# A change to a kernel

A Trainium2 kernel in raw Bass. Each change is traced through the code before it is run; then its result is given, and at the end why.

## The inputs

From the reference program:

~~~python
kernel_name = 'mk_dlrm_tower_d1_rec_r8_207e86'
~~~

The reference program's inputs, by name, type and shape:

~~~text
r_dense_features: float32 [512, 128]
ids: int32 [512, 26]
tbl_0: float32 [12500, 128]
tbl_1: float32 [125000, 128]
tbl_2: float32 [12500, 128]
tbl_3: float32 [12500, 128]
tbl_4: float32 [1250, 128]
tbl_5: float32 [1000, 128]
tbl_6: float32 [1000, 128]
tbl_7: float32 [1250, 128]
tbl_8: float32 [1000, 128]
tbl_9: float32 [1250, 128]
tbl_10: float32 [1000, 128]
tbl_11: float32 [1250, 128]
tbl_12: float32 [12500, 128]
tbl_13: float32 [12500, 128]
tbl_14: float32 [1000, 128]
tbl_15: float32 [1250, 128]
tbl_16: float32 [1000, 128]
tbl_17: float32 [1250, 128]
tbl_18: float32 [1000, 128]
tbl_19: float32 [1000, 128]
tbl_20: float32 [1000, 128]
tbl_21: float32 [1250, 128]
tbl_22: float32 [1000, 128]
tbl_23: float32 [12500, 128]
tbl_24: float32 [1000, 128]
tbl_25: float32 [1250, 128]
W_top1: float32 [607, 512]
b_top1: float32 [512]
W_top2: float32 [512, 256]
b_top2: float32 [256]
W_top3: float32 [256, 1]
~~~

## The kernel

This version passes the check below.

~~~python
import concourse.bass as bass
from concourse import mybir
from contextlib import ExitStack
SELECTED = [5, 6, 8, 10, 14, 16, 18, 19, 20]
ROWS_SELECTED = 1000
TABLES = 26
GATHERED = [f for f in range(TABLES) if f not in SELECTED]
FEATURES = TABLES + 1
SLOT_FEATURES = [0] + [1 + f for f in GATHERED + SELECTED]
SHIFTS = (FEATURES + 1) // 2
P = 128
STRIPS = 4
def pair_places():
    seen, places = set(), []
    for slot in range(FEATURES):
        for shift in range(1, SHIFTS + 1):
            a, b = divmod(slot * FEATURES + slot + shift, FEATURES)
            if a >= FEATURES or (min(a, b), max(a, b)) in seen:
                places.append(None)
                continue
            seen.add((min(a, b), max(a, b)))
            low, high = sorted((SLOT_FEATURES[a], SLOT_FEATURES[b]))
            places.append(low * FEATURES - low * (low + 1) // 2 + high - low - 1)
    assert len(seen) == FEATURES * (FEATURES - 1) // 2
    return places
def build_tower(nc, dense_t, ids_gather, ids_select, tables, table_rows, w1_dense, w1_pairs, b1_cols,
                w2_rows, b2_cols, w3_cols, out):
    fp32 = mybir.dt.float32
    fp32r = mybir.dt.float32r
    int32 = mybir.dt.int32
    ALU = mybir.AluOpType
    ACT = mybir.ActivationFunctionType
    D, B = dense_t.shape
    H1 = w1_dense.shape[2]
    H2 = w2_rows.shape[2]
    M1, M2 = H1 // P, H2 // P
    CHUNKS = B // P
    COLS = P // STRIPS
    FOUR = STRIPS * FEATURES
    BLOCKS = 3
    PER_BLOCK = FEATURES // BLOCKS
    PAIR_P = PER_BLOCK * SHIFTS
    SQUARE = FEATURES + 1
    NG, NS = len(GATHERED), len(SELECTED)
    KS = table_rows.shape[2]
    GROUPS = -(-NG // 4)
    SIZES = [4] * (GROUPS - 3) + [NG - 4 * (GROUPS - 2) - 2, 4, 2]
    STARTS = [sum(SIZES[:g]) for g in range(GROUPS)]
    FILLS, FILL_COLS = 4, 8
    HALF_COLS = FILL_COLS // 2
    turns = [(c, g) for c in range(CHUNKS) for g in range(GROUPS)]
    index_of = {cg: n for n, cg in enumerate(turns)}
    FIRST_GRAM = 2 * GROUPS
    BEFORE_LAYER1 = 3
    assert GROUPS == BEFORE_LAYER1 + 2
    turned_by = [i if i < NS - 2 else FIRST_GRAM - 2 * (NS - 1 - i) for i in range(NS)]
    assert turned_by == sorted(turned_by)
    WARM_UP = 12
    RAW = 3
    ctx = ExitStack()
    with ctx:
        def sb(name, shape, dt=fp32):
            return ctx.enter_context(nc.sbuf_tensor(name, shape, dt))
        def pb(name, shape):
            return ctx.enter_context(nc.psum_tensor(name, shape, fp32))
        def sem(name):
            return ctx.enter_context(nc.semaphore(name))
        ids = sb("ids", [P, CHUNKS * NG], int32)
        ids_rep = sb("ids_rep", [P, RAW, B], int32)
        row_int = sb("row_int", [P, KS], int32)
        row_id = sb("row_id", [P, KS])
        minus_row_id = sb("minus_row_id", [P, KS])
        select = [sb(f"select{i}", [P, KS, B], fp32r) for i in range(2)]
        table = sb("table", [P, RAW, KS, D])
        table_hi = [sb(f"table_hi{i}", [P, KS, D], fp32r) for i in range(2)]
        table_lo = [sb(f"table_lo{i}", [P, KS, D], fp32r) for i in range(2)]
        rows = sb("rows", [P, 2, NG, D])
        feats = sb("feats", [D, B, FEATURES])
        dense = sb("dense", [D, B])
        products = sb("products", [FOUR, 2, FOUR, COLS])
        zeros = sb("zeros", [P, B], mybir.dt.bfloat16)
        distance = sb("distance", [P, B])
        pair_rows = sb("pair_rows", [PAIR_P, BLOCKS, P])
        ident = sb("ident", [P, P])
        w1d = sb("w1d", [D, 2, H1])
        w1d_sum = sb("w1d_sum", [D, H1])
        w1p = sb("w1p", [PAIR_P, BLOCKS, H1])
        w2 = sb("w2", [P, M1, H2])
        w3 = sb("w3", [P, M2])
        b1 = sb("b1", [P, M1])
        b2 = sb("b2", [P, M2])
        h1 = sb("h1", [P, M1, P])
        h2 = sb("h2", [P, M2, P])
        y = sb("y", [1, B])
        scratch = nc.dram_tensor("pairs_scratch", (SQUARE, FEATURES, P), fp32, kind="Internal").ap()
        turned = [pb(f"turned{i}", [D, 4, P]) for i in range(2)]
        gram = [pb(f"gram{i}", [P, FILL_COLS, P]) for i in range(2)]
        mlp = [pb(f"mlp{i}", [P, 4, P]) for i in range(2)]
        mlp_of = [mlp if c < CHUNKS - 1 else turned for c in range(CHUNKS)]
        looked_up = [gram[i // 2][:, 4 * (i % 2):4 * (i % 2) + 4, :].rearrange("p k n -> p (k n)")
                     for i in range(4)]
        ids_in = sem("ids_in")
        dense_in = sem("dense_in")
        ids_rep_in = [sem(f"ids_rep_in{i}") for i in range(RAW)]
        table_in = [sem(f"table_in{i}") for i in range(RAW)]
        w1d_in = sem("w1d_in")
        w1p_in = sem("w1p_in")
        w2_in = sem("w2_in")
        small_in = sem("small_in")
        ident_done = sem("ident_done")
        row_int_done = sem("row_int_done")
        row_id_done = sem("row_id_done")
        zeros_done = sem("zeros_done")
        zeros_out = sem("zeros_out")
        w1_summed = sem("w1_summed")
        gathered = [[sem(f"gathered{half}_{n}") for n in range(NG)] for half in range(2)]
        hi_done = sem("hi_done")
        lo_done = sem("lo_done")
        select_done = sem("select_done")
        distance_done = sem("distance_done")
        select_act = sem("select_act")
        table_used = sem("table_used")
        table_placed = sem("table_placed")
        group_turned = sem("group_turned")
        placed_act = sem("placed_act")
        placed_dve = sem("placed_dve")
        dense_placed = sem("dense_placed")
        fill_done = sem("fill_done")
        kept_act = sem("kept_act")
        kept_dve = sem("kept_dve")
        pairs_out = sem("pairs_out")
        pairs_in = [sem(f"pairs_in{j}") for j in range(BLOCKS)]
        last_strip_out = sem("last_strip_out")
        last_block_in = sem("last_block_in")
        layer1_done = sem("layer1_done")
        h1_act = sem("h1_act")
        h1_dve = sem("h1_dve")
        layer2_done = sem("layer2_done")
        h2_act = sem("h2_act")
        h2_dve = sem("h2_dve")
        layer3_done = sem("layer3_done")
        y_done = sem("y_done")
        out_stored = sem("out_stored")
        block = ctx.enter_context(nc.Block())
        def store_strip(engine, c, strip):
            own = slice(FEATURES * strip, FEATURES * (strip + 1))
            return engine.dma_start(scratch[0:FEATURES, :, strip * COLS:(strip + 1) * COLS],
                                    products[own, c % 2, own, :])
        def load_block(engine, j):
            source = bass.AP(scratch.tensor, (PER_BLOCK * j * (FEATURES + 1) + 1) * P,
                             [[(FEATURES + 1) * P, PER_BLOCK], [P, SHIFTS], [1, P]])
            return engine.dma_start(pair_rows[:, j, :], source)
        def keep_half(engine_copy, c, n, half):
            at = n * FILL_COLS + half * HALF_COLS
            return engine_copy(products[:, c % 2, :, at:at + HALF_COLS].rearrange("p q t -> p t q"),
                               gram[n % 2][0:FOUR, half * HALF_COLS:(half + 1) * HALF_COLS, 0:FOUR])
        def group_to_feats(engine_copy, n):
            c, g = turns[n]
            lo, size = STARTS[g] + 1, SIZES[g]
            return engine_copy(feats[:, c * P:(c + 1) * P, lo:lo + size].rearrange("d b f -> d f b"),
                               turned[n % 2][:, 0:size, :])
        def on_vector(n):
            return n >= FIRST_GRAM and n % 2 == 1
        def wait_placed(engine, n):
            engine.wait_ge(placed_act, sum(not on_vector(i) for i in range(n + 1)))
            if any(on_vector(i) for i in range(n + 1)):
                engine.wait_ge(placed_dve, sum(on_vector(i) for i in range(n + 1)))
        @block.sync
        def _(sp):
            sp.dma_start(ids[:, :], ids_gather).then_inc(ids_in, 16)
            for i in range(NS):
                everywhere = ids_select[i:i + 1, :].broadcast_to([P, B])
                if i >= RAW:
                    sp.wait_ge(lo_done, i - RAW + 1)
                    sp.wait_ge(select_done, (KS - 1) * (i - RAW + 1))
                    sp.wait_ge(select_act, i - RAW + 1)
                sp.dma_start(ids_rep[:, i % RAW, :], everywhere).then_inc(ids_rep_in[i % RAW], 16)
                sp.dma_start(table[:, i % RAW, :, :], table_rows[i]).then_inc(table_in[i % RAW], 16)
                if i == RAW:
                    sp.dma_start(dense[:, :], dense_t).then_inc(dense_in, 16)
            sp.dma_start(w1p[:, :, :], w1_pairs).then_inc(w1p_in, 16)
            sp.dma_start(w1d[:, :, :], w1_dense).then_inc(w1d_in, 16)
            sp.dma_start(w2[:, :, :], w2_rows).then_inc(w2_in, 16)
            sp.dma_start(b1[:, :], b1_cols).then_inc(small_in, 16)
            sp.dma_start(b2[:, :], b2_cols).then_inc(small_in, 16)
            sp.dma_start(w3[:, :], w3_cols).then_inc(small_in, 16)
            sp.wait_ge(zeros_done, 1)
            sp.dma_start(scratch[FEATURES, 0:SHIFTS, :],
                         zeros[0:SHIFTS, 0:2 * P].bitcast(fp32)).then_inc(zeros_out, 16)
            sp.wait_ge(zeros_out, 16)
            for c in range(CHUNKS):
                last = c == CHUNKS - 1
                if c >= 1:
                    for j in range(BLOCKS):
                        sp.wait_ge(pairs_in[j], 16 * c)
                sp.wait_ge(kept_act, FILLS * (c + 1))
                sp.wait_ge(kept_dve, FILLS * (c + 1))
                for strip in range(STRIPS - last):
                    store_strip(sp, c, strip).then_inc(pairs_out, 16)
                if c >= 1:
                    sp.wait_ge(layer1_done, 2 * c)
                sp.wait_ge(pairs_out, 16 * (STRIPS * (c + 1) - last))
                if last:
                    sp.wait_ge(last_strip_out, 16)
                for j in range(BLOCKS - last):
                    load_block(sp, j).then_inc(pairs_in[j], 16)
            sp.wait_ge(y_done, CHUNKS)
            sp.dma_start(out, y[:, :]).then_inc(out_stored, 16)
            sp.wait_ge(out_stored, 16)
        @block.gpsimd
        def _(pool):
            pool.iota(row_int[:, :], [[1, KS]], base=0, channel_multiplier=KS).then_inc(row_int_done, 1)
            pool.memset(ident[:, :], 0.0).then_inc(ident_done, 1)
            pool.wait_ge(ident_done, 1)
            pool.affine_select(out=ident[:, :], in_=ident[:, :], compare_op=ALU.not_equal, fill=1.0,
                               base=0, pattern=[[-1, P]], channel_multiplier=1).then_inc(ident_done, 1)
            pool.wait_ge(ids_in, 16)
            for c in range(CHUNKS):
                for n in range(NG):
                    if c >= 2 and n in STARTS:
                        pool.wait_ge(group_turned, index_of[c - 2, STARTS.index(n)] + 1)
                    col = c * NG + n
                    pool.indirect_dma_start(
                        rows[:, c % 2, n, :], None, tables[GATHERED[n]],
                        bass.IndirectOffsetOnAxis(ids[:, col:col + 1], 0)).then_inc(gathered[c % 2][n], 16)
            for j in range(BLOCKS):
                pool.wait_ge(pairs_in[j], 16 * (CHUNKS - 1))
            pool.wait_ge(kept_act, FILLS * CHUNKS)
            pool.wait_ge(kept_dve, FILLS * CHUNKS)
            store_strip(pool, CHUNKS - 1, STRIPS - 1).then_inc(last_strip_out, 16)
            pool.wait_ge(layer1_done, 2 * (CHUNKS - 1))
            pool.wait_ge(pairs_out, 16 * (STRIPS * CHUNKS - 1))
            pool.wait_ge(last_strip_out, 16)
            load_block(pool, BLOCKS - 1).then_inc(last_block_in, 16)
        @block.scalar
        def _(act):
            def split(i):
                act.wait_ge(table_in[i % RAW], 16 * (i // RAW + 1))
                if i >= 2:
                    act.wait_ge(table_used, i - 1)
                nc.scalar.copy(table_hi[i % 2][:, :, :], table[:, i % RAW, :, :]).then_inc(hi_done, 1)
            def select_last(i):
                act.wait_ge(ids_rep_in[i % RAW], 16 * (i // RAW + 1))
                if i >= 1:
                    act.wait_ge(select_act, i)
                nc.scalar.activation(distance[:, :], ids_rep[:, i % RAW, :], ACT.Abs,
                                     bias=minus_row_id[:, KS - 1:KS]).then_inc(distance_done, 1)
                act.wait_ge(distance_done, i + 1)
                nc.scalar.activation(select[i % 2][:, KS - 1, :], distance[:, :], ACT.Relu, bias=1.0,
                                     scale=-1.0).then_inc(select_act, 1)
            def place_dense():
                act.wait_ge(dense_in, 16)
                for c in range(CHUNKS):
                    now = slice(c * P, (c + 1) * P)
                    op = nc.scalar.copy(feats[:, now, 0].rearrange("d (t s) -> d t s", s=STRIPS),
                                        dense[:, now].rearrange("d (s t) -> d t s", s=STRIPS))
                op.then_inc(dense_placed, 1)
            def place_table(i):
                act.wait_ge(table_used, i + 1)
                nc.scalar.copy(feats[:, :, 1 + NG + i], looked_up[i % 4]).then_inc(table_placed, 1)
            def place_group(n):
                act.wait_ge(group_turned, n + 1)
                group_to_feats(nc.scalar.copy, n).then_inc(placed_act, 1)
            def keep(c):
                for n in range(FILLS):
                    act.wait_ge(fill_done, FILLS * c + n + 1)
                    if n == 0 and c >= 2:
                        act.wait_ge(pairs_out, 16 * STRIPS * (c - 1))
                    keep_half(nc.scalar.copy, c, n, 0).then_inc(kept_act, 1)
            def activate1(c):
                act.wait_ge(layer1_done, 2 * c + 1)
                for m in range(M1 // 2):
                    nc.scalar.activation(h1[:, m, :], mlp_of[c][0][:, m, :], ACT.Relu,
                                         bias=b1[:, m:m + 1]).then_inc(h1_act, 1)
            def activate2(c):
                act.wait_ge(layer2_done, 2 * c + 1)
                nc.scalar.activation(h2[:, 0, :], mlp[0][:, 0, :], ACT.Relu, bias=b2[:, 0:1]).then_inc(h2_act, 1)
            def keep_y(c):
                act.wait_ge(layer3_done, c + 1)
                nc.scalar.copy(y[0:1, c * P:(c + 1) * P], mlp[0][0:1, 0, :]).then_inc(y_done, 1)
            split(0)
            act.wait_ge(row_id_done, 2)
            select_last(0)
            split(1)
            select_last(1)
            for i in range(NS):
                place_table(i)
                if i + 2 < NS:
                    split(i + 2)
                for n in range(turned_by[i - 1] if i else 0, turned_by[i]):
                    place_group(n)
                if i + 2 < NS:
                    select_last(i + 2)
                if i == 4:
                    place_dense()
            keep(0)
            keep(1)
            act.wait_ge(small_in, 48)
            for c in range(2, CHUNKS):
                for g in range(GROUPS):
                    if g == BEFORE_LAYER1:
                        activate1(c - 2)
                    if g == BEFORE_LAYER1 + 1:
                        activate2(c - 2)
                    if not on_vector(index_of[c, g]):
                        place_group(index_of[c, g])
                keep_y(c - 2)
                keep(c)
            for c in range(CHUNKS - 2, CHUNKS):
                activate1(c)
                activate2(c)
                keep_y(c)
        @block.vector
        def _(dve):
            def make_select(i):
                dve.wait_ge(ids_rep_in[i % RAW], 16 * (i // RAW + 1))
                if i >= 2:
                    dve.wait_ge(table_used, i - 1)
                for k in range(KS - 1):
                    nc.vector.tensor_scalar(select[i % 2][:, k, :], ids_rep[:, i % RAW, :], row_id[:, k:k + 1],
                                            None, ALU.is_equal).then_inc(select_done, 1)
            def split(i):
                dve.wait_ge(hi_done, i + 1)
                nc.vector.tensor_tensor(table_lo[i % 2][:, :, :], table[:, i % RAW, :, :],
                                        table_hi[i % 2][:, :, :].bitcast(fp32), ALU.subtract).then_inc(lo_done, 1)
            def keep(c):
                for n in range(FILLS):
                    dve.wait_ge(fill_done, FILLS * c + n + 1)
                    if n == 0 and c >= 2:
                        dve.wait_ge(pairs_out, 16 * STRIPS * (c - 1))
                    keep_half(nc.vector.tensor_copy, c, n, 1).then_inc(kept_dve, 1)
            def place_group(n):
                dve.wait_ge(group_turned, n + 1)
                group_to_feats(nc.vector.tensor_copy, n).then_inc(placed_dve, 1)
            def rectify1(c):
                dve.wait_ge(layer1_done, 2 * c + 2)
                for m in range(M1 // 2, M1):
                    nc.vector.tensor_scalar(h1[:, m, :], mlp_of[c][1][:, m - M1 // 2, :], b1[:, m:m + 1], 0.0,
                                            ALU.add, ALU.max).then_inc(h1_dve, 1)
            def rectify2(c):
                dve.wait_ge(layer2_done, 2 * c + 2)
                nc.vector.tensor_scalar(h2[:, 1, :], mlp[1][:, 0, :], b2[:, 1:2], 0.0,
                                        ALU.add, ALU.max).then_inc(h2_dve, 1)
            nc.vector.memset(zeros[:, :], 0.0).then_inc(zeros_done, 1)
            dve.wait_ge(row_int_done, 1)
            nc.vector.tensor_copy(row_id[:, :], row_int[:, :]).then_inc(row_id_done, 1)
            nc.vector.tensor_scalar(minus_row_id[:, :], row_int[:, :], -1.0, None, ALU.mult).then_inc(row_id_done, 1)
            dve.wait_ge(row_id_done, 1)
            for i in range(NS):
                make_select(i)
                split(i)
            dve.wait_ge(w1d_in, 16)
            nc.vector.tensor_tensor(w1d_sum[:, :], w1d[:, 0, :], w1d[:, 1, :], ALU.add).then_inc(w1_summed, 1)
            keep(0)
            keep(1)
            dve.wait_ge(small_in, 48)
            for c in range(2, CHUNKS):
                for g in range(GROUPS):
                    if g == BEFORE_LAYER1:
                        rectify1(c - 2)
                    if g == BEFORE_LAYER1 + 1:
                        rectify2(c - 2)
                    if on_vector(index_of[c, g]):
                        place_group(index_of[c, g])
                keep(c)
            for c in range(CHUNKS - 2, CHUNKS):
                rectify1(c)
                rectify2(c)
        @block.tensor
        def _(pe):
            def look_up(i):
                pe.wait_ge(hi_done, i + 1)
                if i >= 4:
                    pe.wait_ge(table_placed, i - 3)
                for k in range(KS):
                    if k < KS - 1:
                        pe.wait_ge(select_done, (KS - 1) * i + k + 1)
                    else:
                        pe.wait_ge(select_act, i + 1)
                    nc.tensor.matmul(looked_up[i % 4], table_hi[i % 2][:, k, :], select[i % 2][:, k, :],
                                     start=(k == 0), stop=False)
                pe.wait_ge(lo_done, i + 1)
                for k in range(KS):
                    op = nc.tensor.matmul(looked_up[i % 4], table_lo[i % 2][:, k, :], select[i % 2][:, k, :],
                                          start=False, stop=(k == KS - 1))
                op.then_inc(table_used, 1)
            def turn(n):
                c, g = turns[n]
                if n >= 2:
                    wait_placed(pe, n - 2)
                for i in range(SIZES[g]):
                    pe.wait_ge(gathered[c % 2][STARTS[g] + i], 16 * (c // 2 + 1))
                    op = nc.tensor.transpose(turned[n % 2][:, i, :], rows[:, c % 2, STARTS[g] + i, :], ident[:, :])
                op.then_inc(group_turned, 1)
            def grams(c):
                wait_placed(pe, GROUPS * (c + 1) - 1)
                if c == 0:
                    pe.wait_ge(table_placed, NS)
                    pe.wait_ge(dense_placed, 1)
                for n in range(FILLS):
                    if FILLS * c + n >= 2:
                        pe.wait_ge(kept_act, FILLS * c + n - 1)
                        pe.wait_ge(kept_dve, FILLS * c + n - 1)
                    for k in range(FILL_COLS):
                        at = c * P + (n * FILL_COLS + k) * STRIPS
                        four = feats[:, at:at + STRIPS, :].rearrange("d s f -> d (s f)")
                        op = nc.tensor.matmul(gram[n % 2][0:FOUR, k, 0:FOUR], four, four, start=True, stop=True)
                    op.then_inc(fill_done, 1)
            def layer1(c, blocks):
                for k in blocks:
                    if k == 0:
                        if c == 0:
                            pe.wait_ge(w1_summed, 1)
                            pe.wait_ge(w1p_in, 16)
                            pe.wait_ge(w2_in, 16)
                            pe.wait_ge(small_in, 48)
                        elif c < CHUNKS - 1:
                            pe.wait_ge(y_done, c)
                        weights, moving = w1d_sum[:, :], dense[:, c * P:(c + 1) * P]
                    else:
                        if k == BLOCKS and c == CHUNKS - 1:
                            pe.wait_ge(last_block_in, 16)
                        else:
                            pe.wait_ge(pairs_in[k - 1], 16 * (c + 1))
                        weights, moving = w1p[:, k - 1, :], pair_rows[:, k - 1, :]
                    for m in range(M1):
                        op = nc.tensor.matmul(mlp_of[c][m // 2][:, m % 2, :], weights[:, m * P:(m + 1) * P], moving,
                                              start=(k == 0 and m % 2 == 0), stop=(k == BLOCKS),
                                              skip_group_check=True)
                        if k == BLOCKS and m % 2:
                            op.then_inc(layer1_done, 1)
            def layer2(c):
                HALF = M1 // 2
                if c == CHUNKS - 1:
                    pe.wait_ge(y_done, c)
                else:
                    pe.wait_ge(h1_act, HALF * (c + 1))
                for m in range(M2):
                    for k in range(M1):
                        if m == 0:
                            pe.wait_ge(h1_act if k < HALF else h1_dve, HALF * c + k % HALF + 1)
                        op = nc.tensor.matmul(mlp[m][:, 0, :], w2[:, k, m * P:(m + 1) * P], h1[:, k, :],
                                              start=(k == 0), stop=(k == M1 - 1))
                    op.then_inc(layer2_done, 1)
            def layer3(c):
                for k in range(M2):
                    pe.wait_ge(h2_act if k == 0 else h2_dve, c + 1)
                    op = nc.tensor.matmul(mlp[0][0:1, 0, :], w3[:, k:k + 1], h2[:, k, :],
                                          start=(k == 0), stop=(k == M2 - 1))
                op.then_inc(layer3_done, 1)
            pe.wait_ge(zeros_done, 1)
            for _ in range(WARM_UP):
                nc.tensor.matmul(mlp[1][:, :, :].rearrange("p m n -> p (m n)"), zeros[:, 0:P], zeros[:, :],
                                 start=True, stop=True)
            pe.wait_ge(ident_done, 2)
            for i in range(NS):
                look_up(i)
                for n in range(turned_by[i - 1] if i else 0, turned_by[i]):
                    turn(n)
            grams(0)
            grams(1)
            for c in range(2, CHUNKS):
                groups = [index_of[c, g] for g in range(GROUPS)]
                for n in groups[:BEFORE_LAYER1 - 1]:
                    turn(n)
                layer1(c - 2, [0])
                turn(groups[BEFORE_LAYER1 - 1])
                layer1(c - 2, range(1, BLOCKS + 1))
                turn(groups[BEFORE_LAYER1])
                layer2(c - 2)
                turn(groups[BEFORE_LAYER1 + 1])
                layer3(c - 2)
                grams(c)
            layer1(CHUNKS - 2, range(BLOCKS + 1))
            layer1(CHUNKS - 1, [0])
            layer2(CHUNKS - 2)
            layer3(CHUNKS - 2)
            layer1(CHUNKS - 1, range(1, BLOCKS + 1))
            layer2(CHUNKS - 1)
            layer3(CHUNKS - 1)
def kernel(**inputs):
    import numpy as np
    import concourse.bacc as bacc
    from concourse import mybir
    from concourse.bass_utils import run_bass_kernel_spmd
    w1 = np.asarray(inputs["W_top1"])
    w2 = np.asarray(inputs["W_top2"])
    x = np.asarray(inputs["r_dense_features"])
    ids = np.asarray(inputs["ids"])
    batch, d = x.shape
    n_pairs = FEATURES * (FEATURES - 1) // 2
    h1, h2 = w2.shape
    w1_places = np.stack([np.zeros_like(w1[0]) if row is None else w1[d + row] for row in pair_places()])
    ids_cts = ids.reshape(batch // P, STRIPS, P // STRIPS, TABLES).transpose(0, 2, 1, 3)
    ks = -(-ROWS_SELECTED // P)
    table_rows = np.stack([
        np.concatenate([np.asarray(inputs[f"tbl_{f}"]), np.zeros((ks * P - ROWS_SELECTED, d), np.float32)])
        for f in SELECTED]).reshape(len(SELECTED), P, ks, d)
    arrays = {
        "dense_t": x.T,
        "ids_gather": ids_cts[..., GATHERED].reshape(batch // P, P, -1).transpose(1, 0, 2).reshape(P, -1),
        "ids_select": ids_cts[..., SELECTED].reshape(batch, -1).T,
        "table_rows": table_rows,
        "w1_dense": np.stack([w1[0:d], w1[d + n_pairs:]], axis=1),
        "w1_pairs": w1_places.reshape(3, -1, h1).transpose(1, 0, 2),
        "b1": np.asarray(inputs["b_top1"]).reshape(h1 // P, P).T,
        "w2": w2.reshape(h1 // P, P, h2).transpose(1, 0, 2),
        "b2": np.asarray(inputs["b_top2"]).reshape(h2 // P, P).T,
        "w3": np.asarray(inputs["W_top3"]).reshape(h2 // P, P).T,
    }
    for f in GATHERED:
        arrays[f"tbl_{f}"] = np.asarray(inputs[f"tbl_{f}"])
    arrays = {f"in_{name}": np.ascontiguousarray(a) for name, a in arrays.items()}
    nc = bacc.Bacc("TRN2", target_bir_lowering=False, num_devices=1)
    aps = {name[3:]: nc.dram_tensor(name, a.shape, mybir.dt.from_np(a.dtype), kind="ExternalInput").ap()
           for name, a in arrays.items()}
    out = nc.dram_tensor("out", (1, batch), mybir.dt.float32, kind="ExternalOutput").ap()
    build_tower(nc, aps["dense_t"], aps["ids_gather"], aps["ids_select"],
                {f: aps[f"tbl_{f}"] for f in GATHERED}, aps["table_rows"], aps["w1_dense"], aps["w1_pairs"],
                aps["b1"], aps["w2"], aps["b2"], aps["w3"], out)
    result = run_bass_kernel_spmd(nc, [arrays], core_ids=[0])
    return result.results[0]["out"].reshape(batch, 1)
~~~

## The check

Each version is built for the chip and then run in the instruction-level simulator with its race detector on. The run must end, and the outputs must be finite and agree with the reference within bounds. A version can fail by a data race, a semaphore race, a deadlock, NaN or inf, wrong values, a read of memory that it has not written, or a refusal by the build. The simulator fills memory that was never written with NaN and refuses most reads of bytes that still belong to an earlier tile.

## Change 1, to the kernel above

~~~diff
--- before.py
+++ after.py
@@ -96,7 +96,6 @@
         turned = [pb(f"turned{i}", [D, 4, P]) for i in range(2)]
         gram = [pb(f"gram{i}", [P, FILL_COLS, P]) for i in range(2)]
         mlp = [pb(f"mlp{i}", [P, 4, P]) for i in range(2)]
-        mlp_of = [mlp if c < CHUNKS - 1 else turned for c in range(CHUNKS)]
         looked_up = [gram[i // 2][:, 4 * (i % 2):4 * (i % 2) + 4, :].rearrange("p k n -> p (k n)")
                      for i in range(4)]
         ids_in = sem("ids_in")
@@ -141,6 +140,10 @@
         layer3_done = sem("layer3_done")
         y_done = sem("y_done")
         out_stored = sem("out_stored")
+        def layer1_place(c, m):
+            return mlp[m // 2][:, m % 2, :] if c < CHUNKS - 1 else looked_up[m][:, 0:P]
+        def layer1_tiles_done(c, m):
+            return M1 * c + (m | 1 if c < CHUNKS - 1 else m) + 1
         block = ctx.enter_context(nc.Block())
         def store_strip(engine, c, strip):
             own = slice(FEATURES * strip, FEATURES * (strip + 1))
@@ -154,13 +157,19 @@
             at = n * FILL_COLS + half * HALF_COLS
             return engine_copy(products[:, c % 2, :, at:at + HALF_COLS].rearrange("p q t -> p t q"),
                                gram[n % 2][0:FOUR, half * HALF_COLS:(half + 1) * HALF_COLS, 0:FOUR])
+        def last_columns(engine_copy, quarter):
+            lo = quarter * HALF_COLS // 2
+            at = (FILLS - 1) * FILL_COLS + lo
+            return engine_copy(
+                products[:, (CHUNKS - 1) % 2, :, at:at + HALF_COLS // 2].rearrange("p q t -> p t q"),
+                gram[(FILLS - 1) % 2][0:FOUR, lo:lo + HALF_COLS // 2, 0:FOUR])
         def group_to_feats(engine_copy, n):
             c, g = turns[n]
             lo, size = STARTS[g] + 1, SIZES[g]
             return engine_copy(feats[:, c * P:(c + 1) * P, lo:lo + size].rearrange("d b f -> d f b"),
                                turned[n % 2][:, 0:size, :])
         def on_vector(n):
-            return n >= FIRST_GRAM and n % 2 == 1
+            return n >= FIRST_GRAM and turns[n][1] % 2 == 1
         def wait_placed(engine, n):
             engine.wait_ge(placed_act, sum(not on_vector(i) for i in range(n + 1)))
             if any(on_vector(i) for i in range(n + 1)):
@@ -193,12 +202,12 @@
                 if c >= 1:
                     for j in range(BLOCKS):
                         sp.wait_ge(pairs_in[j], 16 * c)
-                sp.wait_ge(kept_act, FILLS * (c + 1))
+                sp.wait_ge(kept_act, FILLS * (c + 1) + last)
                 sp.wait_ge(kept_dve, FILLS * (c + 1))
                 for strip in range(STRIPS - last):
                     store_strip(sp, c, strip).then_inc(pairs_out, 16)
                 if c >= 1:
-                    sp.wait_ge(layer1_done, 2 * c)
+                    sp.wait_ge(layer1_done, M1 * c)
                 sp.wait_ge(pairs_out, 16 * (STRIPS * (c + 1) - last))
                 if last:
                     sp.wait_ge(last_strip_out, 16)
@@ -225,10 +234,10 @@
                         bass.IndirectOffsetOnAxis(ids[:, col:col + 1], 0)).then_inc(gathered[c % 2][n], 16)
             for j in range(BLOCKS):
                 pool.wait_ge(pairs_in[j], 16 * (CHUNKS - 1))
-            pool.wait_ge(kept_act, FILLS * CHUNKS)
+            pool.wait_ge(kept_act, FILLS * CHUNKS + 1)
             pool.wait_ge(kept_dve, FILLS * CHUNKS)
             store_strip(pool, CHUNKS - 1, STRIPS - 1).then_inc(last_strip_out, 16)
-            pool.wait_ge(layer1_done, 2 * (CHUNKS - 1))
+            pool.wait_ge(layer1_done, M1 * (CHUNKS - 1))
             pool.wait_ge(pairs_out, 16 * (STRIPS * CHUNKS - 1))
             pool.wait_ge(last_strip_out, 16)
             load_block(pool, BLOCKS - 1).then_inc(last_block_in, 16)
@@ -263,14 +272,17 @@
                 group_to_feats(nc.scalar.copy, n).then_inc(placed_act, 1)
             def keep(c):
                 for n in range(FILLS):
-                    act.wait_ge(fill_done, FILLS * c + n + 1)
+                    act.wait_ge(fill_done, 2 * (FILLS * c + n) + 1)
                     if n == 0 and c >= 2:
                         act.wait_ge(pairs_out, 16 * STRIPS * (c - 1))
                     keep_half(nc.scalar.copy, c, n, 0).then_inc(kept_act, 1)
+                if c == CHUNKS - 1:
+                    act.wait_ge(fill_done, 2 * FILLS * CHUNKS)
+                    last_columns(nc.scalar.copy, 3).then_inc(kept_act, 1)
             def activate1(c):
-                act.wait_ge(layer1_done, 2 * c + 1)
-                for m in range(M1 // 2):
-                    nc.scalar.activation(h1[:, m, :], mlp_of[c][0][:, m, :], ACT.Relu,
+                for m in range(0, M1, 2):
+                    act.wait_ge(layer1_done, layer1_tiles_done(c, m))
+                    nc.scalar.activation(h1[:, m, :], layer1_place(c, m), ACT.Relu,
                                          bias=b1[:, m:m + 1]).then_inc(h1_act, 1)
             def activate2(c):
                 act.wait_ge(layer2_done, 2 * c + 1)
@@ -325,17 +337,20 @@
                                         table_hi[i % 2][:, :, :].bitcast(fp32), ALU.subtract).then_inc(lo_done, 1)
             def keep(c):
                 for n in range(FILLS):
-                    dve.wait_ge(fill_done, FILLS * c + n + 1)
+                    dve.wait_ge(fill_done, 2 * (FILLS * c + n + 1))
                     if n == 0 and c >= 2:
                         dve.wait_ge(pairs_out, 16 * STRIPS * (c - 1))
-                    keep_half(nc.vector.tensor_copy, c, n, 1).then_inc(kept_dve, 1)
+                    if c == CHUNKS - 1 and n == FILLS - 1:
+                        last_columns(nc.vector.tensor_copy, 2).then_inc(kept_dve, 1)
+                    else:
+                        keep_half(nc.vector.tensor_copy, c, n, 1).then_inc(kept_dve, 1)
             def place_group(n):
                 dve.wait_ge(group_turned, n + 1)
                 group_to_feats(nc.vector.tensor_copy, n).then_inc(placed_dve, 1)
             def rectify1(c):
-                dve.wait_ge(layer1_done, 2 * c + 2)
-                for m in range(M1 // 2, M1):
-                    nc.vector.tensor_scalar(h1[:, m, :], mlp_of[c][1][:, m - M1 // 2, :], b1[:, m:m + 1], 0.0,
+                for m in range(1, M1, 2):
+                    dve.wait_ge(layer1_done, layer1_tiles_done(c, m))
+                    nc.vector.tensor_scalar(h1[:, m, :], layer1_place(c, m), b1[:, m:m + 1], 0.0,
                                             ALU.add, ALU.max).then_inc(h1_dve, 1)
             def rectify2(c):
                 dve.wait_ge(layer2_done, 2 * c + 2)
@@ -405,7 +420,8 @@
                         at = c * P + (n * FILL_COLS + k) * STRIPS
                         four = feats[:, at:at + STRIPS, :].rearrange("d s f -> d (s f)")
                         op = nc.tensor.matmul(gram[n % 2][0:FOUR, k, 0:FOUR], four, four, start=True, stop=True)
-                    op.then_inc(fill_done, 1)
+                        if (k + 1) % HALF_COLS == 0:
+                            op.then_inc(fill_done, 1)
             def layer1(c, blocks):
                 for k in blocks:
                     if k == 0:
@@ -416,6 +432,9 @@
                             pe.wait_ge(small_in, 48)
                         elif c < CHUNKS - 1:
                             pe.wait_ge(y_done, c)
+                        else:
+                            pe.wait_ge(kept_act, FILLS * CHUNKS + 1)
+                            pe.wait_ge(kept_dve, FILLS * CHUNKS)
                         weights, moving = w1d_sum[:, :], dense[:, c * P:(c + 1) * P]
                     else:
                         if k == BLOCKS and c == CHUNKS - 1:
@@ -424,21 +443,20 @@
                             pe.wait_ge(pairs_in[k - 1], 16 * (c + 1))
                         weights, moving = w1p[:, k - 1, :], pair_rows[:, k - 1, :]
                     for m in range(M1):
-                        op = nc.tensor.matmul(mlp_of[c][m // 2][:, m % 2, :], weights[:, m * P:(m + 1) * P], moving,
-                                              start=(k == 0 and m % 2 == 0), stop=(k == BLOCKS),
-                                              skip_group_check=True)
-                        if k == BLOCKS and m % 2:
+                        clears = k == 0 and (m % 2 == 0 or c == CHUNKS - 1)
+                        op = nc.tensor.matmul(layer1_place(c, m), weights[:, m * P:(m + 1) * P], moving,
+                                              start=clears, stop=(k == BLOCKS), skip_group_check=True)
+                        if k == BLOCKS:
                             op.then_inc(layer1_done, 1)
             def layer2(c):
-                HALF = M1 // 2
                 if c == CHUNKS - 1:
                     pe.wait_ge(y_done, c)
                 else:
-                    pe.wait_ge(h1_act, HALF * (c + 1))
+                    pe.wait_ge(h1_dve, M1 // 2 * c + 1)
                 for m in range(M2):
                     for k in range(M1):
                         if m == 0:
-                            pe.wait_ge(h1_act if k < HALF else h1_dve, HALF * c + k % HALF + 1)
+                            pe.wait_ge(h1_dve if k % 2 else h1_act, M1 // 2 * c + k // 2 + 1)
                         op = nc.tensor.matmul(mlp[m][:, 0, :], w2[:, k, m * P:(m + 1) * P], h1[:, k, :],
                                               start=(k == 0), stop=(k == M1 - 1))
                     op.then_inc(layer2_done, 1)
~~~

### Trace

1. The hunks, in order.
- `mlp_of` removed; `turned` no longer holds layer 1 of the last chunk.
- `layer1_place`: last chunk goes to `looked_up[m][:, 0:P]`, inside `gram`. `layer1_tiles_done`: new wait values.
- `last_columns`: copies a quarter of `gram[1]` into `products`.
- `on_vector`: parity of the group g, not of the turn n (`placed_act`, `placed_dve`).
- SP and Pool: `kept_act` plus 1 for the last chunk; `layer1_done` waits become `M1 * c`.
- ScalarE `keep`: new `fill_done` values, one extra copy. `activate1`: even m.
- VectorE `keep`: new `fill_done` values, quarter 2 on the last fill. `rectify1`: odd m.
- `grams`: `fill_done` incremented twice per fill.
- `layer1`: new `kept_*` waits, `clears`, one increment per m.
- `layer2`: waits on `h1_act`/`h1_dve` changed.

2. Sizes. `zeros [P, B]` is the moving operand into `mlp[1]` flattened to 512 columns, so B = 512 and CHUNKS = 4. `mlp[m // 2]` over two tensors gives M1 = 4; M2 = 2. NG = 17, GROUPS = 5, SIZES = [4, 4, 3, 4, 2], FIRST_GRAM = 10. `gram[i]` is 8 × 128 × 4 = 4096 bytes per partition, two banks if it starts on a 2 KiB boundary (`turned` before it is 2048 bytes each). Columns k = 0..3 form the first bank, k = 4..7 the second. FOUR = 108 partitions touch all four quadrants. `mlp[i]` is one bank.

3. `fill_done`. The matmuls k = 3 and k = 7 each increment; fill number f = 4c + n yields 2f + 1 and 2f + 2, 32 in all. ScalarE waits 2f + 1 and reads k = 0..3, first bank, while TensorE writes k = 4..7, second bank. Does that collide? The Trainium skill page "PSUM — Partial Sum Buffer" states that accesses on different banks run clean and that matmuls complete in program order, so the count 2f + 1 means k = 0..3 are written. VectorE waits 2f + 2 and reads the second bank after k = 7. For f = 0: 1 and 2; for f = 15: 31 and 32. Both are reachable.

4. Reuse of `gram` by TensorE: `pe.wait_ge(kept_act, FILLS * c + n - 1)` and the same on `kept_dve`. Each engine still increments once per fill up to f = 15, so fill f waits for both readers of f − 2. The extra `kept_act` increment is number 17 and comes after every such wait.

5. `last_columns`. `quarter * HALF_COLS // 2` is (quarter × 4) // 2: quarter 2 gives lo = 4, quarter 3 gives lo = 6. `at` = 24 + 4 = 28 and 24 + 6 = 30. VectorE writes `products[:, 1, :, 28:30]`, ScalarE `30:32` after its own `24:28`; all 32 columns are written and the elements are disjoint. The sources are `gram[1][0:108, 4:6, 0:108]` and `gram[1][0:108, 6:8, 0:108]`, bytes 2048..3071 and 3072..4095 of `gram[1]`: both in its second bank, on the same partitions.

6. What orders these two reads? VectorE: `dve.wait_ge(fill_done, 2 * (FILLS * c + n + 1))` = 32, then `last_columns(nc.vector.tensor_copy, 2)`. ScalarE: waits 31, copies half 0, then `act.wait_ge(fill_done, 2 * FILLS * CHUNKS)` = 32, then `last_columns(nc.scalar.copy, 3)`. ScalarE has no wait on `kept_dve`, VectorE none on `kept_act`. Both are released by the same increment. The same page of the Trainium skill says a ScalarE read with a VectorE read on one bank × quadrant raises the collision error even at disjoint columns, and colliding readers get wrong data. In the earlier code the halves kept ScalarE on the first bank and VectorE on the second. Here two engines read one bank with no semaphore between them: a PSUM bank conflict. The missing order holds on every schedule; overlap in time depends on how long ScalarE's half-0 copy takes.

7. `on_vector`. Chunk 2, n = 10..14: g odd is n = 11, 13, as before. Chunk 3, n = 15..19: VectorE now takes n = 16, 18 instead of 15, 17, 19. `wait_placed` counts with the same function, and each engine places in rising n. `turn(n)` waits for n − 2, the earlier reader of `turned[n % 2]`. Consecutive turns use different banks. A cycle? In chunk 3 ScalarE places g = 0, 2, then `activate1`, `activate2`, g = 4; VectorE places g = 1, `rectify1`, g = 3, `rectify2`. TensorE's `turn(g3)` needs g = 1, `turn(g4)` needs g = 2; both come before the layer waits on their engines. `grams(3)` needs all five, and g = 4 follows `activate2`, fed by `layer2` issued earlier. No deadlock.

8. `layer1_done`, four per chunk. For c < 3, m = 0, 1 wait 4c + 2 and m = 2, 3 wait 4c + 4, so TensorE has finished the bank read. But ScalarE reads `mlp[0][:, 0, :]` (m = 0) and VectorE reads `mlp[0][:, 1, :]` (m = 1), both released by `layer1_done` = 4c + 2. Before the change ScalarE read only `mlp[0]` and VectorE only `mlp[1]`. Now both read bank `mlp[0]` on all 128 partitions, then both read `mlp[1]` at 4c + 4. No wait on `h1_act` in `rectify1`, none on `h1_dve` in `activate1`. This is a second unordered same-bank pair, and it is met at c = 0, inside the loop trip c = 2, well before the one in step 6. At g == 3 both engines have finished their earlier placements, so both sit at the same wait.

9. `layer2` overwriting `mlp[0]`: it waits `h1_dve` ≥ 2c + 1 (m = 1 read) and, at k = 0, `h1_act` ≥ 2c + 1 (m = 0 read). k = 1, 2, 3 wait `h1_dve` 2c + 1, `h1_act` 2c + 2, `h1_dve` 2c + 2, matching the writers of `h1[:, k, :]`. `mlp[1]` is written at m = 1, after all four waits.

10. Last chunk. `looked_up[0..3]` are four separate banks; each gets `start` at k = 0, so no group clears another's bits. The waits `kept_act` 17 and `kept_dve` 16 precede the first write. Readers wait 13, 14, 15, 16, one bank each. SP waits 17/16 and `layer1_done` 12; Pool likewise; all values are reached.

11. `h1` overwrite for chunk c + 1 waits on `layer1_done`, incremented by matmuls issued after `layer2(c)`; for chunk 3 the k = 3 matmuls follow `layer3(2)`. That order covers it.

12. Weighing. Counts, coverage and start flags close; no deadlock or unwritten read appears. Two unordered ScalarE/VectorE reads of one PSUM bank remain: `activate1(0)` with `rectify1(0)` on `mlp[0]`, met first, and the `last_columns` pair on `gram[1]`. Both are read against read at disjoint columns, so a pass is possible only if the detector ignores such pairs; the Trainium skill does not say what the simulator flags. The forecast is a bank conflict on `mlp[0]`.

Verdict before the run: it fails with a data race (chance of passing: 22 in 100).

### Result

The version failed with a data race.

~~~text
PsumBankConflict: PSUM bank conflict (core 0): Activation READ(mlp0) and the earlier DVE READ(mlp0) both use PSUM bank 6, partitions 0-31, and nothing orders them: the earlier instruction is DVE instruction #86 and engine Activation is only synchronized with DVE instructions through #82.
Prior Instruction I-708 : DVE TensorScalarPtr wait:S[layer1_done]>=2 out=[dt.float32@h1_set+128:[[512, 128], [1, 128]]] in=[dt.float32@mlp0_set+128:[[512, 128], [1, 128]], dt.float32@b1_set+1:[[4, 128], [1, 1]], 0] op0=AluOpType.add reverse0=False op1=AluOpType.max reverse1=False apply_transpose=False is_tensor_scalar_addr=False is_scalar_tensor_tensor=False is_tensor_tensor_scan=False negate_second_output=False  update:S[h1_dve]++1
Current Instruction I-523 : ACT Activation wait:S[layer1_done]>=2 out=[dt.float32@h1_set:[[512, 128], [1, 128]]] in=[dt.float32@mlp0_set:[[512, 128], [1, 128]], dt.float32@b1_set:[[4, 128], [1, 1]], 1, 0] func=ActivationFunctionType.Relu  update:S[h1_act]++1
~~~

## Trying a fix

Step 8 found this fault: "Activation READ(mlp0)" is `activate1(0)`, I-523, and the earlier DVE READ is `rectify1(0)`, I-708; both wait `layer1_done` at 2 on bank 6. Regrouping the tiles by reader gives each engine its own bank. Step 6's `last_columns` pair on `gram[1]` needs a semaphore.

~~~diff
--- before.py
+++ after.py
@@ -142,7 +142,7 @@
         out_stored = sem("out_stored")
         def layer1_place(c, m):
-            return mlp[m // 2][:, m % 2, :] if c < CHUNKS - 1 else looked_up[m][:, 0:P]
+            return mlp[m % 2][:, m // 2, :] if c < CHUNKS - 1 else looked_up[m][:, 0:P]
         def layer1_tiles_done(c, m):
-            return M1 * c + (m | 1 if c < CHUNKS - 1 else m) + 1
+            return M1 * c + (m | 2 if c < CHUNKS - 1 else m) + 1
         block = ctx.enter_context(nc.Block())
         def store_strip(engine, c, strip):
@@ -279,4 +279,5 @@
                 if c == CHUNKS - 1:
                     act.wait_ge(fill_done, 2 * FILLS * CHUNKS)
+                    act.wait_ge(kept_dve, FILLS * CHUNKS)
                     last_columns(nc.scalar.copy, 3).then_inc(kept_act, 1)
             def activate1(c):
@@ -444,5 +445,5 @@
                         weights, moving = w1p[:, k - 1, :], pair_rows[:, k - 1, :]
                     for m in range(M1):
-                        clears = k == 0 and (m % 2 == 0 or c == CHUNKS - 1)
+                        clears = k == 0 and (m < 2 or c == CHUNKS - 1)
                         op = nc.tensor.matmul(layer1_place(c, m), weights[:, m * P:(m + 1) * P], moving,
                                               start=clears, stop=(k == BLOCKS), skip_group_check=True)
@@ -453,5 +454,5 @@
                     pe.wait_ge(y_done, c)
                 else:
-                    pe.wait_ge(h1_dve, M1 // 2 * c + 1)
+                    pe.wait_ge(h1_act, M1 // 2 * (c + 1))
                 for m in range(M2):
                     for k in range(M1):
~~~

ScalarE now reads only `mlp[0]` after 4c + 3, VectorE only `mlp[1]` after 4c + 4. For c < 3 tiles 0 and 1 clear their banks; tiles 2 and 3 do not. `layer2` waits for both ScalarE reads before writing `mlp[0]`, and its k = 3 wait covers `mlp[1]`. `kept_dve` at 16 orders the `gram[1]` reads; VectorE reaches it without needing ScalarE's last copy, so no cycle forms. The risk left is a fault later in the run that this one hid. Chance of passing: 88 in 100.

The patched version passed the check.

The run confirms that the five edits together pass; no hunk was tested alone, and the patched version was not run on a chip. The patch cures the fault. "ScalarE now reads only `mlp[0]` after 4c + 3, VectorE only `mlp[1]` after 4c + 4" holds in layer 1 for c < 3; in chunk 3 both engines read `looked_up[m]`, each tile after its own count. The `kept_dve` wait gives up the overlap of the two `last_columns` copies; alternatively, VectorE could keep that whole half with `keep_half`.

## Why change 1 failed

The rule comes from the message and from the Trainium skill page "PSUM — Partial Sum Buffer", which agree: two engines may not use one bank × quadrant at once, even both reading at disjoint columns. That page reports a collision error and mostly wrong read data, so a chip would be harmed too wherever the two reads overlap in time (not run). Before the change, ScalarE read only `mlp_of[c][0]` and VectorE only `mlp_of[c][1]` in layer 1.

The trace in hindsight. Step 8 decided it, with the pair that the message names, met at c = 0. Step 12 left open whether the detector ignores read-against-read pairs at disjoint columns; the message shows that it flags them. Its count of two unordered pairs is short: step 8 also found the reads of `mlp[1]` at 4c + 4, and both of its pairs recur for c = 1 and 2. The regrouping removes them all. Step 2 rested on an assumed bank alignment; the message puts both `mlp0` reads in bank 6. The second fault, step 6's two `last_columns` reads of `gram[1]`, was not reported and not run alone. The patched version orders them with the wait on `kept_dve`.

To carry over. When a change redistributes PSUM evacuation between ScalarE and VectorE, list the bank that each read touches and the semaphore value that releases it. Two accesses by different engines to one bank and quadrant, two reads included, need separate banks or quadrants, or a wait between them, even at disjoint columns.
